# A change to a kernel

A Trainium2 kernel in raw Bass. Each change is traced through the code before it is run; then its result is given, and at the end why.

## The inputs

From the reference program:

~~~python
kernel_name = 'mk_gnn_preln_d4_gnn_r8_20fe96'
~~~

The reference program's inputs, by name, type and shape:

~~~text
x: float32 [6250, 128]
src: int32 [106250]
dst: int32 [106250]
L0_gnn_mlp_w1: float32 [256, 64]
L0_gnn_mlp_b1: float32 [64]
L0_gnn_mlp_w2: float32 [64, 1]
L0_gnn_mlp_b2: float32 [1]
L0_gnn_conv_w: float32 [128, 128]
L0_gnn_conv_b: float32 [128]
L1_gnn_W1: float32 [128, 256]
L1_gnn_b1: float32 [256]
L1_gnn_W2: float32 [256, 128]
L1_gnn_b2: float32 [128]
L2_gnn_Wm1: float32 [128, 256]
L2_gnn_bm1: float32 [256]
L2_gnn_Wm2: float32 [256, 128]
L2_gnn_bm2: float32 [128]
L2_gnn_Wn1: float32 [256, 256]
L2_gnn_bn1: float32 [256]
L2_gnn_Wn2: float32 [256, 128]
L2_gnn_bn2: float32 [128]
L3_gnn_W0: float32 [128, 128]
L3_gnn_b0: float32 [128]
L3_gnn_W1: float32 [128, 128]
L3_gnn_b1: float32 [128]
L3_gnn_W2: float32 [128, 128]
L3_gnn_b2: float32 [128]
~~~

## The kernel

This version passes the check below. Parts that the changes do not touch are left out, as marked.

~~~python
import concourse.bass as bass
from concourse import mybir
from contextlib import ExitStack
P = 128
N = 6250
E = 106250
D = 128
MH = 64
HID = 256
EPS = 1e-5
WIN_SHIFT = 7
NW = -(-N // P)
# ... lines 13 to 16 left out
STEPS = T + NW - 1
S = 4
# ... lines 19 to 22 left out
KEYS = 3
NORMS = 4
GROUPS = -(-STEPS // S)
KPAD = TPAD
# ... lines 27 to 33 left out
assert KPAD >= GROUPS * S and 1 << WIN_SHIFT == P
# ... lines 35 to 40 left out
RUN = 1024
RUN_TILES = RUN // P
RUNS = -(-E // RUN)
SLOTS = RUNS - 1
RA = RUNS // S
COLS = RUNS * RUN_TILES
SCATTERS = COLS // S
DUMP = (1 << SRC_BITS) - 1
HALVES = ((0, 25), (25, DB))
HALF_C = 25
AR = 5
LAYERS = 6
EARLY = [[], [], []]
UNITS = []
for n, (w0, w1) in enumerate(SETS):
    UNITS += [(0, SPARE + n, 0, DB, "spare")] + [(0, w, 0, DB, "whole") for w in range(w0, w1)]
    UNITS += [(1, w, c0, c1, "early") for b0, b1, c0, c1 in EARLY[n] for w in range(b0, b1)]
LATE_C = {w: max((c1 for one in EARLY for b0, b1, c0, c1 in one if b0 <= w < b1), default=0) for w in range(DB)}
for q in range(1, LAYERS):
    UNITS += [(q, SPARE, 0, DB, "spare")]
    UNITS += [(q, w, LATE_C[w], DB, "late") if q == 1 and LATE_C[w] else (q, w, 0, DB, "whole") for w in range(DB)]
FIRST = {q: UNITS.index((q, SPARE, 0, DB, "spare")) for q in range(LAYERS)}
# ... lines 63 to 68 stand in the diff
    if value > 0:
        eng.wait_ge(sem, value)
def pipeline(count, stages):
    for at in range(count + max(lag for lag, _ in stages)):
        for lag, stage in stages:
            if 0 <= at - lag < count:
                stage(at - lag)
def build(nc, a, out):
    f32, i32, bf16, f16 = mybir.dt.float32, mybir.dt.int32, mybir.dt.bfloat16, mybir.dt.float16
    ALU, ACT, AX = mybir.AluOpType, mybir.ActivationFunctionType, mybir.AxisListType
    ENG = mybir.EngineType
    table = nc.dram_tensor("table", (NW * P, MH + D), f32, kind="Internal").ap()
    h_rows = nc.dram_tensor("h_rows", (GROUPS, P, S * D), f32, kind="Internal").ap()
    low_list = nc.dram_tensor("low_list", (KPAD, P), bf16, kind="Internal").ap()
    edge_list = [nc.dram_tensor(n, (TPAD, P), i32, kind="Internal").ap() for n in ("src_list", "dst_list")]
    key_list = nc.dram_tensor("key_list", (KPAD, P), f32, kind="Internal").ap()
    adj = nc.dram_tensor("adj", (BLOCKS * P << ROW_BITS, 1), f16, kind="Internal").ap()
    adj_rows = adj.rearrange("(w p r) o -> w p (r o)", p=P, r=1 << ROW_BITS)
    with ExitStack() as ctx, ExitStack() as early:
        def sb(name, shape, dt=f32, at=ctx):
            return at.enter_context(nc.sbuf_tensor(name, shape, dt))
        def sem(name):
            return ctx.enter_context(nc.semaphore(name))
# ... lines 92 to 128 left out
        key_row = room[:, 0:KEYS * RUN].rearrange("p (r t e) -> p r t e", r=KEYS, t=RUN_TILES)
        assert KEYS * RUN <= DB * P // 2
# ... lines 131 to 134 left out
        w_down = {n: sb("w_" + n, [P, 2, D]) for n in ("L1_gnn_W2", "L2_gnn_Wm2", "L2_gnn_Wn2")}
        b_row = {n: sb("b_" + n, [P, D]) for n in ("L0_gnn_conv_b", "L1_gnn_b2", "L2_gnn_bm2", "L2_gnn_bn2",
                                                   "L3_gnn_b0", "L3_gnn_b1", "L3_gnn_b2")}
        b_col = {n: sb("b_" + n, [P, 2]) for n in ("L1_gnn_b1", "L2_gnn_bm1", "L2_gnn_bn1")}
        b_mlp1 = sb("b_mlp1", [P, MH])
        w_mlp2 = sb("w_mlp2", [P, MH])
        b_mlp2 = sb("b_mlp2", [P, 1])
        half_b2 = sb("half_b2", [P, 1])
        src_of = sb("src_of", [P, KPAD], i32, early)
        local_dst = sb("local_dst", [P, KPAD], f32, early)
        window_of = sb("window_of", [P, KPAD], i32, early)
        weight = sb("weight", [P, KPAD], f32, early)
        tile_of = sb("tile_of", [P, TC], i32, early)
        dst_mlp = sb("dst_mlp", [P, NB, PARTS, MH], bf16, early)
        key = sb("key", [P, KPAD], f32, early)
        chunk_of = sb("chunk_of", [P, KPAD], f32, early)
# ... lines 151 to 165 stand in the diff
        in_sets = sb("in_sets", [P, EARLIER, TC], f32, early)
        in_sets_p = sb("in_sets_p", [P, EARLIER], f32, early)
        last_window_i = sb("last_window_i", [P, TC], i32, early)
        last_window = sb("last_window", [P, TC], f32, early)
        last_step = sb("last_step", [P, TC], f32, early)
        tile_iota = sb("tile_iota", [P, TC], f32, early)
        new_weight = sb("new_weight", [P, 2, S], f32, early)
        rest = sb("rest", [P, 2, S], f32, early)
        weight_parts = sb("weight_parts", [P, 2, S, PARTS + 1], bf16, early)
        logit = sb("logit", [P, 2, S], f32, early)
        tanh_half = sb("tanh_half", [P, 2, S], f32, early)
        h = sb("h", [P, NB, D], f32, early)
        with ExitStack() as first:
            step_iota = sb("step_iota", [P, KPAD], f32, first)
            window_f = sb("window_f", [P, KPAD], f32, first)
            under_rows = sb("under_rows", [P, RING * S * (MH + D) - 2 * KPAD], f32, first)
            lists = sb("lists", [P, 2, TC, P], i32, first)
            carried = sb("carried", [P, SLOTS * RUN_TILES], f32, first)
            spare_row = sb("spare_row", [P, SLOTS, RUN_TILES], f32, first)
# ... lines 185 to 205 left out
        early.close()
# ... lines 207 to 219 left out
        zero16 = slot_of[:, :, :].rearrange("p w j -> p (w j)").bitcast(f16)
        rows_i = lists[:, :, :, :]
        spot = acc.ap().rearrange("p b d -> p (b d)")
        REACHED = TC * KPAD // 2
        reached = spot[:, 0:REACHED].bitcast(bf16).rearrange("p (c k) -> p c k", c=TC)
        rows_f = spot[:, 0:2 * TC * P].rearrange("p (e c j) -> p e c j", e=2, c=TC)
        rows_s = rows_f.bitcast(i32)
        low_i = spot[:, 2 * TC * P:3 * TC * P].bitcast(i32).rearrange("p (c j) -> p c j", c=TC)
        low_b = spot[:, 3 * TC * P:3 * TC * P + TC * P // 2].bitcast(bf16).rearrange("p (c j) -> p c j", c=TC)
        rows_n = rows_f
        src_i, dst_i = (rows_n[:, e, :, :].rearrange("p c j -> p (c j)").bitcast(i32) for e in range(2))
        src_mlp = spot[:, REACHED:REACHED + NW * MH].rearrange("p (b m) -> p b m", b=NW)
        assert 3 * TC * P + TC * P // 2 <= REACHED and REACHED + NW * MH <= NB * D
        ps = ctx.enter_context(nc.psum_tensor("ps", [P, 4096], f32))
        BANK = 512
# ... lines 235 to 241 stand in the diff
            "p r h (s t c) -> p r h s t c", s=S // 2, t=PARTS)
        ps_node_t = ps[:, 0:2 * BANK].rearrange("p (r n) -> p r n", r=2)
        ps_node = ps[:, 2 * BANK:4 * BANK].rearrange("p (r b d) -> p r b d", r=2, b=MB)
        ps_tile_halves = ps[:, 4 * BANK:6 * BANK].rearrange("p (h k) -> p h k", h=2)[:, :, 0:KPAD // 2]
        ps_tile_t = ps[:, 6 * BANK:6 * BANK + TC]
        ps_needed = ps[:, 7 * BANK:7 * BANK + EARLIER]
        ps_edges = ps[:, 4 * BANK:4 * BANK + 2 * TC * P].rearrange("p (e k) -> p e k", e=2)
        ps_changes = ps[:, 4 * BANK:6 * BANK].rearrange("p (h k) -> p h k", h=2)[:, :, 0:KPAD // 2]
        ps_runs = ps_changes
        ps_keys = ps[:, 4 * BANK:4 * BANK + KPAD]
        ps_carry_b = ps[:, 6 * BANK:6 * BANK + SLOTS]
        ps_carry_p = ps[:, 7 * BANK:7 * BANK + 1]
        ps_sum = [ps[:, k * BANK:k * BANK + PARTS * D] for k in range(3)]
        ps_turn = ps[:, 3 * BANK:3 * BANK + 2 * D].rearrange("p (n d) -> p n d", n=2)
        ps_up = ps[:, 4 * BANK:4 * BANK + 2 * D].rearrange("p (h d) -> p h d", h=2)
        ps_down = ps[:, 5 * BANK:5 * BANK + D]
# ... lines 258 to 263 left out
        LAYER = [GCN1, MESSAGE, UPDATE, GCN3A, GCN3B, GCN3C]
# ... lines 265 to 267 left out
        iotas = sem("iotas")
        prep = sem("prep")
# ... lines 270 to 314 left out
        in_sets_set = sem("in_sets_set")
        combined = sem("combined")
        spared = sem("spared")
        needed_counted = sem("needed_counted")
        needed_set = sem("needed_set")
        rows_n_set = sem("rows_n_set")
        nat_turned = sem("nat_turned")
        nat_set = sem("nat_set")
        nat_changes = sem("nat_changes")
        changed_set = sem("changed_set")
        runs_counted = sem("runs_counted")
        keys_set = sem("keys_set")
        keys_turned = sem("keys_turned")
        key_rows_set = sem("key_rows_set")
        keys_stored = sem("keys_stored")
        key_row_in = [sem(f"key_row_in{j}") for j in range(KEYS)]
# ... lines 331 to 336 stand in the diff
        gathered = [sem(f"gathered{j}") for j in range(RING)]
        onehots = sem("onehots")
        rows_kept = [sem(f"rows_kept{j}") for j in range(RING)]
        rows_back = [sem(f"rows_back{j}") for j in range(RING)]
        low_in = [sem(f"low_in{j}") for j in range(LOW)]
        low_turned = sem("low_turned")
        spread = sem("spread")
        picking = sem("picking")
        picked = sem("picked")
        measured = sem("measured")
        degrees_set = sem("degrees_set")
        summed = sem("summed")
        added = sem("added")
        e_turned = sem("e_turned")
        e_turned_sb = sem("e_turned_sb")
        e_dst = sem("e_dst")
# ... lines 353 to 373 left out
        d_root = sem("d_root")
        d_own = sem("d_own")
        out_set = sem("out_set")
        out_stored = sem("out_stored")
        NODE_LOADS = 5
        LOADS = len(w_conv) + len(w_up) + len(w_down) + 1 + len(b_row) + 2 * len(b_col)
        STEPS_READ = 8
        CLEARING = 20
        block = ctx.enter_context(nc.Block())
        def node_blocks(i):
            return i * MB, min((i + 1) * MB, NW)
        def rows_gathered(eng, g):
            eng.wait_ge(gathered[g % RING], 16 * S * (g // RING + 1))
        def counted(g):
            return range(COLS * g // GROUPS, COLS * (g + 1) // GROUPS)
        def runs_begun(g):
# ... lines 390 to 395 stand in the diff
        def windows(g, engine):
            at = window_of[READ_FROM:READ_FROM + 1, bass.ds(g * S, S)]
            return nc.values_load_multi_w_load_instructions(
                at, engines=[engine], min_val=0, max_val=NW - 1,
                skip_runtime_bounds_check_because="a step's window is at most the last one, as the merge path has it")[1]
        def pieces_of(c0, c1, kind):
            if kind in ("spare", "whole"):
                return HALVES
            return ((c0, c1),) if c1 - c0 <= HALF_C else ((c0, (c0 + c1) // 2), ((c0 + c1) // 2, c1))
        PIECES = [(u, c0, c1) for u, (q, w, u0, u1, kind) in enumerate(UNITS) if kind != "spare" or q == 0
                  for c0, c1 in pieces_of(u0, u1, kind)]
        PIECE = {(u, c0): n for n, (u, c0, c1) in enumerate(PIECES)}
        LAST_PIECE = {u: n for n, (u, c0, c1) in enumerate(PIECES)}
        SPARE_PIECES = {}
        for n, (u, c0, c1) in enumerate(PIECES):
            if UNITS[u][4] == "spare":
# ... lines 412 to 419 left out
        def _(sp):
# ... lines 421 to 456 left out
            for g in range(GROUPS):
                rows_gathered(sp, g)
                sp.dma_start(h_rows[g].rearrange("p (s d) -> p s d", s=S), rows_0[:, g % RING, :, MH:MH + D]).then_inc(rows_kept[g % RING], 16)
                for n in runs_begun(g + 3) if g + 3 < GROUPS else ():
# ... lines 461 to 465 left out
            for j in range(RING):
                sp.wait_ge(rows_kept[j], 16 * len(range(j, GROUPS, RING)))
            sp.wait_ge(inverses_split, 1)
            for g in range(GROUPS):
# ... lines 470 to 472 left out
                after(sp, summed, GROUPS + g - RING + 1 if g >= RING else 0)
                sp.dma_start(rows[:, g % RING, :, :].rearrange("p s d -> p (s d)"), h_rows[g]).then_inc(rows_back[g % RING], 16)
            sp.wait_ge(added, GROUPS * S)
            for n, (u, c0, c1) in enumerate(PIECES):
                q, w, u0, u1, kind = UNITS[u]
                if kind == "spare" and c0 == 0:
# ... lines 479 to 481 left out
                    else:
                        sp.wait_ge(needed_set, 1)
                        at_least = sp.value_load(needed[0:1, w - SPARE:w - SPARE + 1], min_val=16 * RUN_TILES, max_val=16 * SCATTERS)
# ... lines 485 to 498 left out
                sp.dma_start(out[b * P:b * P + rows_here, :], x[0:rows_here, b, :]).then_inc(out_stored, 16)
            sp.wait_ge(node_table_stored, 32 * MC)
            sp.wait_ge(low_stored, 16)
            sp.wait_ge(lists_stored, 32)
            sp.wait_ge(out_stored, 16 * DB)
        @block.gpsimd
        def _(pool):
            nc.gpsimd.iota(step_iota[:, :], [[1, KPAD]], base=0, channel_multiplier=0,
                           allow_small_or_imprecise_dtypes=True).then_inc(iotas, 1)
            nc.gpsimd.iota(tile_iota[:, :], [[P, TC]], base=0, channel_multiplier=1,
                           allow_small_or_imprecise_dtypes=True).then_inc(iotas, 1)
            nc.gpsimd.iota(window_iota[:, :], [[1, P]], base=0, channel_multiplier=0,
                           allow_small_or_imprecise_dtypes=True).then_inc(iotas, 1)
            nc.gpsimd.memset(ones[:, :], 1.0).then_inc(iotas, 1)
            pool.wait_ge(iotas, 4)
            nc.gpsimd.affine_select(out=ident[:, :], in_=ones[:, :], compare_op=ALU.is_equal, fill=0.0, base=0,
# ... lines 515 to 521 stand in the diff
            nc.gpsimd.tensor_copy(window_iota_b[:, :], window_iota[:, :]).then_inc(iotas, 1)
# ... lines 523 to 529 stand in the diff
            nc.gpsimd.iota(dump[:, :], [[1, S]], base=DUMP * P, channel_multiplier=1 << ROW_BITS).then_inc(iotas, 1)
            nc.gpsimd.iota(dump_f[:, :].rearrange("p (r i) -> p r i", i=S), [[0, RUN_TILES], [1, S]], base=DUMP * P, channel_multiplier=1 << ROW_BITS,
                           allow_small_or_imprecise_dtypes=True).then_inc(iotas, 1)
            nc.gpsimd.iota(spare_row[:, :, :], [[1, SLOTS], [0, RUN_TILES]], base=SPARE * P, channel_multiplier=0,
                           allow_small_or_imprecise_dtypes=True).then_inc(iotas, 1)
            nc.gpsimd.iota(chunk_iota[:, :, :], [[0, PARTS], [1, DB]], base=0, channel_multiplier=0,
                           allow_small_or_imprecise_dtypes=True).then_inc(iotas, 1)
            nc.gpsimd.memset(ones_b, 1.0).then_inc(iotas, 1)
            nc.gpsimd.memset(zero16, 0.0).then_inc(zero_set, 1)
            pool.wait_ge(tile_of_set, 1)
            pool.wait_ge(lists_stored, 32)
            for e in range(2):
                for c in range(TC):
                    nc.gpsimd.indirect_dma_start(out=rows_s[:, e, c, :], out_offset=None, in_=edge_list[e][:, :],
                                                 in_offset=bass.IndirectOffsetOnAxis(ap=tile_of[:, c:c + 1], axis=0)).then_inc(steps_in, 16)
            def gather(g):
# ... lines 546 to 551 left out
            def scatter(g):
                pool.wait_ge(deduped, g // RUN_TILES + 1)
# ... lines 554 to 560 left out
            for g in range(GROUPS):
# ... lines 562 to 566 left out
        def _(act):
# ... lines 568 to 582 left out
            def relu_nodes(i):
                b0, b1 = node_blocks(i)
                act.wait_ge(node_fed, i + 1)
                nc.scalar.activation(h[:, b0:b1, :], node_pre[:, i % 2, 0:b1 - b0, :], ACT.Relu).then_inc(h_set, 1)
            def copy_nodes(i):
# ... lines 588 to 590 left out
                nc.scalar.activation(node_t[:, i % 2, 0:(b1 - b0) * P], ps_node_t[:, i % 2, 0:(b1 - b0) * P], ACT.Relu).then_inc(node_turned_sb, 1)
            def take_first_part(i):
                b0, b1 = node_blocks(i)
                act.wait_ge(src_mlp_set, i + 1)
                nc.scalar.copy(dst_mlp[:, b0:b1, 0, :], ps_node[:, i % 2, 0:b1 - b0, MH:2 * MH]).then_inc(first_parts, 1)
            pipeline(MC, [(2, take_first_part), (0, relu_nodes), (0, copy_nodes)])
            def copy_onehot(g):
                act.wait_ge(e_turned, g + 1)
                after(act, e_dst, g - 1)
                nc.scalar.copy(onehot_t[:, g % 2], ps_onehot_t[:, g % 2]).then_inc(e_turned_sb, 1)
            def gelu_group(g):
                act.wait_ge(e_pre, g + 1)
                after(act, e_scaled, g - 1)
                nc.scalar.activation(gelu[:, g % 2], pre[:, g % 2], ACT.Gelu).then_inc(e_gelu, 1)
            def tanh_group(g):
                act.wait_ge(e_logit, g + 1)
                after(act, e_weight, g - 1)
                nc.scalar.activation(tanh_half[:, g % 2], logit[:, g % 2], ACT.Tanh, bias=half_b2[:, 0:1],
# ... lines 609 to 621 stand in the diff
                after(act, onehots, GROUPS + g - 1 if g > 1 else 0)
                for s in range(S):
                    k = g * S + s
                    last = nc.scalar.activation(distance[:, g % 2, s, :], window_iota[:, :], ACT.Abs, bias=local_dst[:, k:k + 1], scale=-1.0)
                last.then_inc(measured, 1)
            def weigh(g):
                act.wait_ge(picked, g + 1)
                act.wait_ge(measured, g + 1)
                after(act, summed, GROUPS + g - SUMS + 1 if g >= SUMS else 0)
                for s in range(S):
                    last = nc.scalar.activation(onehot[:, g % SUMS, s, :], distance[:, g % 2, s, :], ACT.Relu, bias=norm[:, g % NORMS, s:s + 1],
                                                scale=-4.0)
                last.then_inc(onehots, 1)
            act.wait_ge(inverses_split, 1)
            pipeline(GROUPS, [(0, measure), (1, weigh)])
            def scale_sums(i):
                b0, b1 = node_blocks(i)
                act.wait_ge(conv_fed, i + 1)
                for b in range(b0, b1):
                    last = nc.scalar.activation(node_pre[:, i % 2, b - b0, :], node_pre[:, i % 2, b - b0, :], ACT.Copy, scale=dinv[:, 0, b:b + 1])
# ... lines 642 to 650 left out
            def keep_norms(i):
                b0, b1 = node_blocks(i)
                act.wait_ge(conv_normed, i + 1)
                nc.scalar.activation(parts[0][:, b0:b1, 0, :], conv_norm[:, i % 2, 0:b1 - b0, :], ACT.Relu).then_inc(conv_first, 1)
                for b in range(b0, b1):
                    last = nc.scalar.activation(acc[:, b, :], conv_norm[:, i % 2, b - b0, :], ACT.Relu, scale=dinv[:, 1, b:b + 1])
                last.then_inc(conv_kept, 1)
            pipeline(MC, [(0, scale_sums), (3, keep_norms), (0, copy_sums), (2, take_roots)])
# ... lines 659 to 663 left out
            def copy_source(q, w):
# ... lines 665 to 667 left out
                if LAYER[q]["kind"] == "message":
                    nc.scalar.activation(source_t[:, 0, :], ps_turn[:, 0, :], ACT.Relu).then_inc(d_turned_sb, 1)
                    act.wait_ge(sourced, n + 1)
                    nc.scalar.activation(acc[:, w, :], source[:, 0, :], ACT.Relu).then_inc(acc_set, 1)
# ... lines 672 to 675 left out
            def relu_hidden(q, w):
                if "up" in LAYER[q]:
                    act.wait_ge(d_upped, uppings(q) + w + 1)
                    after(act, d_multiplied, q * DB + w)
                    for half in range(2):
                        last = nc.scalar.activation(hidden[:, half, :], ps_up[:, half, :], ACT.Relu,
                                                    bias=LAYER[q]["up_b"][:, half:half + 1])
# ... lines 683 to 696 left out
        def _(pe):
            pe.wait_ge(iotas, 18)
# ... lines 699 to 709 left out
            nc.tensor.matmul(ps_needed, ones[:, :], in_sets_p[:, :], start=True, stop=True).then_inc(needed_counted, 1)
# ... lines 711 to 733 left out
            pipeline(MC, [(0, turn_nodes), (1, multiply_nodes), (1, turn_steps)])
# ... lines 735 to 741 left out
            ends = dst_nat[:, RUN_TILES - 1:RUN_TILES - 1 + RUN_TILES * SLOTS:RUN_TILES]
# ... lines 743 to 753 left out
            for k in range(2):
                in_half = changed[:, k * (KPAD // 2):(k + 1) * (KPAD // 2)]
                nc.tensor.matmul(ps_runs[:, k, :], upto, in_half, start=True, stop=False)
                to, of = (t.rearrange("p (n t) -> p n t", t=RUN_TILES) for t in (ps_runs[:, k, :], in_half))
                for d in range(1, RUN_TILES):
                    nc.tensor.matmul(to[:, :, d:], ones_b, of[:, :, 0:RUN_TILES - d], start=False, stop=False)
# ... lines 760 to 762 left out
            for c in range(TC):
                last = nc.tensor.transpose(ps_keys[:, c * P:(c + 1) * P], key[:, c * P:(c + 1) * P], ident[:, :])
# ... lines 765 to 798 left out
            def sum_rows(g):
                pe.wait_ge(onehots, GROUPS + g + 1)
# ... lines 801 to 810 left out
            pipeline(GROUPS, [(4, sum_degrees), (1, dst_half), (0, turn_onehots)])
            add_no_degrees(False)
            pe.wait_ge(inverses_split, 1)
            pipeline(GROUPS, [(0, spread_inverses), (2, sum_rows)])
            pe.wait_ge(added, GROUPS * S)
# ... lines 816 to 831 left out
            pipeline(MC, [(0, turn_sums), (1, multiply_sums)])
            def add_sources(u, c0, c1):
                q, w, u0, u1, kind = UNITS[u]
                for c in range(c0, c1):
                    if c == u0:
                        after(pe, reduced, u - 2)
                    if q > 0 and kind == "spare":
# ... lines 839 to 846 left out
                        continue
# ... lines 848 to 852 left out
                    if kind == "early" and c in (u0, u1 - 2, u1 - 1):
# ... lines 854 to 856 left out
                    last = nc.tensor.matmul(ps_sum[u % 3], halves[:, n % AR, c - at, :],
                                            parts[q % 2][:, c, :, :].rearrange("p t d -> p (t d)"),
                                            start=(c == u0), stop=(kind in ("spare", "early") and c == u1 - 1))
# ... lines 860 to 927 left out
        def _(dve):
# ... lines 929 to 937 left out
            nc.vector.memset(key[:, COLS:KPAD], 0.0)
            nc.vector.memset(place[:, COLS:KPAD], 0)
# ... lines 940 to 943 left out
            dve.wait_ge(iotas, 18)
            link(nc.vector.scalar_tensor_tensor(last_step[:, :], last_window[:, :], float(NW - 1), tile_iota[:, :],
                                                ALU.min, ALU.add))
# ... lines 947 to 949 left out
            for n in range(EARLIER):
                last = nc.vector.tensor_scalar(in_sets[:, n, :], last_window[:, :], float(SETS[n][1]), None, ALU.is_lt)
            link(last)
            nc.vector.tensor_reduce(in_sets_p[:, :], in_sets[:, :, :], AX.X, ALU.add).then_inc(in_sets_set, 1)
            def node_stats_of(n):
# ... lines 955 to 961 left out
                nc.vector.tensor_scalar(node_rstd[:, b0:b1], node_moments[:, b0:b1, 1], EPS, None, ALU.add).then_inc(variances, 1)
# ... lines 963 to 981 left out
            link(nc.vector.tensor_scalar(needed[:, :], needed[:, :], float(16 * RUN_TILES), float(16 * RUN_TILES), ALU.mult, ALU.add))
# ... lines 983 to 989 left out
            def norm_nodes(i):
# ... lines 991 to 993 left out
                for b in range(b0, b1):
                    last = nc.vector.tensor_scalar(node_pre[:, i % 2, b - b0, :], x[:, b, :], node_moments[:, b, 0:1], node_rstd[:, b:b + 1],
                                                   ALU.subtract, ALU.mult)
                last.then_inc(node_fed, 1)
            def take_src(i):
                b0, b1 = node_blocks(i)
                dve.wait_ge(node_multiplied, i + 1)
                nc.vector.tensor_tensor(src_mlp[:, b0:b1, :], ps_node[:, i % 2, 0:b1 - b0, 0:MH],
                                        b_mlp1[:, :].unsqueeze(1).to_broadcast([P, b1 - b0, MH]), ALU.add).then_inc(src_mlp_set, 1)
# ... lines 1003 to 1016 left out
            def take_steps(i):
                if i == STEPS_READ:
                    dve.wait_ge(edges_turned, 1)
                    link(nc.vector.tensor_copy(src_of[:, :], ps_edges[:, 0, :]))
                    nc.vector.scalar_tensor_tensor(local_dst[:, :], window_f[:, :], -float(P), ps_edges[:, 1, :],
                                                   ALU.mult, ALU.add).then_inc(steps_set, 1)
            dve.wait_ge(node_weights_in, 16 * NODE_LOADS)
            pipeline(MC, [(2, take_src), (0, norm_nodes), (0, read_steps), (2, split_nodes), (3, take_steps)])
# ... lines 1025 to 1027 left out
            link(nc.vector.tensor_scalar(half_b2[:, :], b_mlp2[:, :], 0.5, None, ALU.mult))
            dve.wait_ge(nat_turned, 1)
            nc.vector.tensor_copy(key[:, :], ps_edges[:, 0, :])
# ... lines 1031 to 1034 left out
            of_runs = dst_nat[:, RUN_TILES:COLS].rearrange("p (n t) -> p n t", t=RUN_TILES)
            in_runs = carried[:, :].rearrange("p (n t) -> p n t", t=RUN_TILES)
            nc.vector.tensor_copy(carry_p[0:SLOTS, :], ps_carry_p[0:SLOTS, :])
            nc.vector.tensor_tensor(in_runs, of_runs, ps_carry_b.unsqueeze(2).to_broadcast([P, SLOTS, RUN_TILES]), ALU.is_equal)
            link(nc.vector.tensor_scalar(late[:, :], ps_carry_b, float(P * SETS[0][1]), None, ALU.is_ge))
            for n in range(1, EARLIER):
                link(nc.vector.scalar_tensor_tensor(late[:, :], ps_carry_b, float(P * SETS[n][1]), late[:, :], ALU.is_ge, ALU.add))
            link(nc.vector.scalar_tensor_tensor(spare_row[:, :, :], late[:, :].unsqueeze(2).to_broadcast([P, SLOTS, RUN_TILES]), float(P),
                                                spare_row[:, :, :], ALU.mult, ALU.add))
            link(nc.vector.tensor_tensor(spare_row[:, :, :], spare_row[:, :, :], of_runs, ALU.subtract))
            link(nc.vector.tensor_tensor(spare_row[:, :, :], spare_row[:, :, :], in_runs, ALU.mult))
            link(nc.vector.tensor_tensor(of_runs, of_runs, spare_row[:, :, :], ALU.add))
            nc.vector.tensor_copy(src_i[:, :], key[:, :])
# ... lines 1048 to 1053 left out
            link(nc.vector.tensor_scalar(src_i[:, :], src_i[:, :], DUMP * P, None, ALU.bitwise_and))
            def by_tile(t):
                return t[:, 0:COLS].rearrange("p (a i r) -> p a i r", i=S, r=RUN_TILES)
            def by_group(t):
                return t[:, 0:COLS].rearrange("p (a r i) -> p a i r", i=S, r=RUN_TILES)
            for half in range(0, RA, 7):
                last = nc.vector.tensor_tensor(by_group(place)[:, half:min(half + 7, RA)], by_tile(dst_i)[:, half:min(half + 7, RA)],
                                               by_tile(src_i)[:, half:min(half + 7, RA)], ALU.bitwise_or)
            link(last)
            for k in range(2):
                at = COLS - 1 - (1 - k) * S
                last = nc.vector.copy_predicated(place[:, at:at + 1], pad[:, k:k + 1], dump[:, S - 1:S])
            link(last)
            dve.wait_ge(runs_counted, 1)
            by_half = key[:, :].rearrange("p (h k) -> p h k", h=2)
            nc.vector.scalar_tensor_tensor(by_half, ps_runs, float(1 << ROW_BITS), by_half, ALU.mult, ALU.add).then_inc(keys_set, 1)
# ... lines 1070 to 1075 stand in the diff
                due[0] += 1
                n, r = t // RUN_TILES, t % RUN_TILES
# ... lines 1078 to 1089 stand in the diff
                    compare()
# ... lines 1091 to 1102 stand in the diff
                for s in range(S):
                    k = g * S + s
                    last = nc.vector.tensor_scalar(onehot_b[:, g % HELD, s, :], window_iota_b[:, :], local_dst[:, k:k + 1], None, ALU.is_equal)
                last.then_inc(onehots, 1)
                compare_for(g)
            def add_halves(g):
                dve.wait_ge(e_dst, g + 1)
                after(dve, e_gelu, g - 1)
                rows_gathered(dve, g)
                nc.vector.tensor_tensor(pre[:, g % 2], ps_mlp[:, g % 2, 0:S, :], rows_0[:, g % RING, :, 0:MH], ALU.add).then_inc(e_pre, 1)
            def reduce_logits(g):
                dve.wait_ge(e_gelu, g + 1)
                nc.vector.tensor_tensor(scaled[:, g % 2], gelu[:, g % 2], w_mlp2[:, :].unsqueeze(1).to_broadcast([P, S, MH]),
                                        ALU.mult).then_inc(e_scaled, 1)
                dve.wait_ge(e_scaled, g + 1)
                after(dve, e_tanh, g - 1)
                nc.vector.tensor_reduce(logit[:, g % 2], scaled[:, g % 2], AX.X, ALU.add).then_inc(e_logit, 1)
            def write_weights(g):
                dve.wait_ge(e_tanh, g + 1)
                now, left, split = new_weight[:, g % 2], rest[:, g % 2], weight_parts[:, g % 2]
                nc.vector.tensor_scalar(now, tanh_half[:, g % 2], 0.5, 0.5, ALU.mult, ALU.add).then_inc(splitting, 1)
                compare_for(g + 4, 1)
                dve.wait_ge(splitting, g * 4 + 1)
                nc.vector.tensor_copy(weight[:, g * S:(g + 1) * S], now)
                after(dve, summed, g - 1)
                nc.vector.tensor_copy(split[:, :, 0], now).then_inc(splitting, 1)
                compare_for(g + 4, 1)
                dve.wait_ge(splitting, g * 4 + 2)
                nc.vector.tensor_tensor(left, now, split[:, :, 0], ALU.subtract).then_inc(splitting, 1)
                compare_for(g + 4, 1)
                dve.wait_ge(splitting, g * 4 + 3)
                nc.vector.tensor_copy(split[:, :, 1], left).then_inc(splitting, 1)
                compare_for(g + 4, 1)
# ... lines 1136 to 1141 stand in the diff
                nc.vector.tensor_tensor(deg[:, :, 0], deg[:, :, 0], deg[:, :, part], ALU.add).then_inc(inverses, 1)
                dve.wait_ge(inverses, part)
            both = deg[:, :, 0:PARTS + 1:PARTS].rearrange("p b c -> p c b")
            nc.vector.tensor_scalar(deg_ok[:, :, :], both, 1.0, 0.0, ALU.add, ALU.is_gt)
            nc.vector.tensor_scalar(dinv[:, :, :], both, 1.0, 1e-30, ALU.add, ALU.max).then_inc(inverses, 1)
            dve.wait_ge(degree_roots, 1)
            nc.vector.reciprocal(dinv[:, :, :], dinv[:, :, :]).then_inc(inverses, 1)
            dve.wait_ge(inverses, PARTS + 1)
            nc.vector.tensor_tensor(dinv[:, :, :], dinv[:, :, :], deg_ok[:, :, :], ALU.mult).then_inc(inverses, 1)
            dve.wait_ge(inverses, PARTS + 2)
            link(nc.vector.tensor_copy(inv_parts[:, 0, :], dinv[:, 0, 0:DB]))
            link(nc.vector.tensor_tensor(inv_left[:, :], dinv[:, 0, 0:DB], inv_parts[:, 0, :], ALU.subtract))
            link(nc.vector.tensor_copy(inv_parts[:, 1, :], inv_left[:, :]))
            nc.vector.tensor_tensor(inv_parts[:, 2, :], inv_left[:, :], inv_parts[:, 1, :], ALU.subtract).then_inc(inverses_split, 1)
            nc.vector.tensor_scalar(carry_of[0:SLOTS, :], chunk_iota[0:SLOTS, 0, :], -float(P), carry_p[0:SLOTS, 0:1], ALU.mult, ALU.add)
            link(nc.vector.tensor_tensor(h[:, 0:NW, :], h[:, 0:NW, :], dinv[:, 0, 0:NW].unsqueeze(2).to_broadcast([P, NW, D]), ALU.mult))
            def turn_low(g):
                dve.wait_ge(low_in[g % LOW], 16 * (g // LOW + 1))
                after(dve, spread, g - 1)
                nc.vector.tensor_scalar(low_t[:, g % 2, :, :].rearrange("p s e -> p (s e)"), low_row[:, g % LOW, :], tile_iota[:, 0:1], None,
                                        ALU.is_equal).then_inc(low_turned, 1)
            def pick(g):
                j = g % 2
                dve.wait_ge(spread, g + 1)
                for s in range(S):
                    k = g * S + s
                    last = nc.vector.scalar_tensor_tensor(inv_all[:, s, :, :], chunk_iota[:, :, :], chunk_of[:, k:k + 1],
                                                          ps_inv[:, j, s // 2, s % 2, :, :], ALU.is_equal, ALU.mult,
                                                          accum_out=inv_src[:, j, s:s + 1])
                last.then_inc(picking, 1)
                dve.wait_ge(picking, g + 1)
                after(dve, onehots, GROUPS + g - NORMS + 1 if g >= NORMS else 0)
                nc.vector.tensor_tensor(norm[:, g % NORMS, :], inv_src[:, j, :], weight[:, g * S:(g + 1) * S], ALU.mult).then_inc(picked, 1)
            def add_products(g, window):
                dve.wait_ge(summed, GROUPS + g + 1)
                for s in range(S):
                    after(dve, added, g * S + s - 1)
                    to = (acc, h)[s % 2][:, bass.ds(window[s], 1), :].rearrange("p o d -> p (o d)")
                    nc.vector.tensor_tensor(to, to, products[:, g % SUMS, s, :], ALU.add).then_inc(added, 1)
            dve.wait_ge(cleared, NW)
            for g in range(GROUPS + SUMS):
                window = windows(g - SUMS, ENG.DVE) if g >= SUMS else None
                if g < GROUPS:
                    turn_low(g)
                if 0 < g <= GROUPS:
# ... lines 1187 to 1189 left out
            dve.wait_ge(added, GROUPS * S)
# ... lines 1191 to 1195 left out
            def add_sums(i):
                b0, b1 = node_blocks(i)
                after(dve, conv_turned, i - 1)
                nc.vector.tensor_tensor(node_pre[:, i % 2, 0:b1 - b0, :], acc[:, b0:b1, :], h[:, b0:b1, :], ALU.add).then_inc(conv_fed, 1)
            def add_result(i):
                b0, b1 = node_blocks(i)
                dve.wait_ge(conv_multiplied, i + 1)
                nc.vector.tensor_tensor(x[:, b0:b1, :], x[:, b0:b1, :], ps_node[:, i % 2, 0:b1 - b0, :], ALU.add).then_inc(conv_taken, 1)
# ... lines 1204 to 1210 left out
                nc.vector.tensor_scalar(rstd[:, :], moments[:, :, 1], EPS, None, ALU.add).then_inc(conv_variances, 1)
            def norm_result(i):
# ... lines 1213 to 1215 left out
                own(nc.vector.tensor_tensor(rstd[:, 0:b1 - b0], rstd[:, 0:b1 - b0], dinv[:, 1, b0:b1], ALU.mult))
                for b in range(b0, b1):
                    last = nc.vector.tensor_scalar(conv_norm[:, i % 2, b - b0, :], x[:, b, :], moments[:, b - b0, 0:1], rstd[:, b - b0:b - b0 + 1],
                                                   ALU.subtract, ALU.mult)
# ... lines 1220 to 1229 left out
            pipeline(MC, [(4, split_result), (0, add_sums), (3, norm_result), (2, add_result)])
            dve.wait_ge(conv_written, MC)
            dve.wait_ge(zeroed, 16 * (BLOCKS + 1))
            for w in range(DB):
                nc.vector.tensor_scalar(slot_of[0:SLOTS, w, :], window_iota_b[0:SLOTS, :], carry_of[0:SLOTS, w:w + 1], None,
                                        ALU.is_equal).then_inc(slotted, 1)
# ... lines 1236 to 1240 left out
            def normalize_block(w, into):
                step(nc.vector.bn_stats(stats_d[:, :], x[:, w, :]))
                step(nc.vector.bn_aggr(moments_d[:, :], stats_d[:, :]))
                nc.vector.tensor_scalar(rstd_d[:, :], moments_d[:, 1:2], EPS, None, ALU.add).then_inc(d_var, 1)
# ... lines 1245 to 1247 left out
                return nc.vector.tensor_scalar(into, x[:, w, :], moments_d[:, 0:1], rstd_d[:, 0:1], ALU.subtract, ALU.mult)
            def reduce_sum(u, into):
                nc.vector.tensor_reduce(into, ps_sum[u % 3].rearrange("p (t d) -> p d t", t=PARTS), AX.X, ALU.add).then_inc(reduced, 1)
# ... lines 1251 to 1266 left out
            def combine(k, u):
                for half, (c0, c1) in enumerate(HALVES):
# ... lines 1269 to 1272 left out
                    else:
                        dve.wait_ge(combined, 2 * k)
                        nc.vector.tensor_tensor(spare_sum[:, c0:c1, :], spare_sum[:, c0:c1, :], halves[:, n % AR, 0:c1 - c0, :],
                                                ALU.add).then_inc(combined, 1)
            def take_early(u):
# ... lines 1278 to 1280 left out
                step(nc.vector.scalar_tensor_tensor(acc[:, w, :], summed_f[:, :], dinv[:, 1, w:w + 1], acc[:, w, :], ALU.mult, ALU.add))
            def take_sums(u):
# ... lines 1283 to 1293 left out
                if kind == "message":
                    step(nc.vector.scalar_tensor_tensor(norm_d[:, :], summed_f[:, :], inv, acc[:, w, :], ALU.mult, ALU.add))
                    step(nc.vector.scalar_tensor_tensor(x[:, w, :], norm_d[:, :], 0.0, x[:, w, :], ALU.max, ALU.add))
                    normalize_block(w, source[:, 0, :]).then_inc(sourced, 1)
                else:
                    nc.vector.scalar_tensor_tensor(source[:, 0, :], summed_f[:, :], inv, acc[:, w, :], ALU.mult, ALU.add).then_inc(sourced, 1)
            def set_table(q, w):
# ... lines 1301 to 1308 left out
                if kind == "gcn1":
                    taken(nc.vector.tensor_scalar(table_d[:, :], ps_down, inv, None, ALU.mult))
                elif kind == "message":
                    taken(nc.vector.tensor_tensor(table_d[:, :], ps_down, b_row["L2_gnn_bm2"][:, :], ALU.add))
                elif kind == "update":
                    taken(nc.vector.tensor_tensor(x[:, w, :], x[:, w, :], ps_down, ALU.add))
                    step(nc.vector.tensor_tensor(x[:, w, :], x[:, w, :], b_row["L2_gnn_bn2"][:, :], ALU.add))
                    dve.wait_ge(acc_set, w + 1)
                    step(nc.vector.tensor_tensor(x[:, w, :], x[:, w, :], acc[:, w, :], ALU.add))
                    step(normalize_block(w, norm_d[:, :]))
                    step(nc.vector.tensor_scalar(table_d[:, :], norm_d[:, :], 0.0, inv, ALU.max, ALU.mult))
                elif kind == "gcn3":
                    taken(nc.vector.tensor_tensor(norm_d[:, :], ps_down, one["b"][:, :], ALU.add))
                    step(nc.vector.tensor_scalar(table_d[:, :], norm_d[:, :], 0.0, inv, ALU.max, ALU.mult))
                else:
                    taken(nc.vector.tensor_tensor(x[:, w, :], x[:, w, :], ps_down, ALU.add))
                    nc.vector.tensor_tensor(x[:, w, :], x[:, w, :], one["b"][:, :], ALU.add).then_inc(out_set, 1)
                    return
                if kind == "gcn1":
                    step(nc.vector.scalar_tensor_tensor(acc[:, w, :], table_d[:, :], inv, b_row["L1_gnn_b2"][:, :], ALU.mult, ALU.add))
                elif kind != "message":
                    step(nc.vector.tensor_scalar(acc[:, w, :], table_d[:, :], inv, None, ALU.mult))
# ... lines 1331 to 1357 left out
~~~

## The check

Each version is built for the chip and then run in the instruction-level simulator with its race detector on. The run must end, and the outputs must be finite and agree with the reference within bounds. A version can fail by a data race, a semaphore race, a deadlock, NaN or inf, wrong values, a read of memory that it has not written, or a refusal by the build. The simulator fills memory that was never written with NaN and refuses most reads of bytes that still belong to an earlier tile. The race detector takes semaphore waits and drains, with what follows from them, as order. Queue order serves between TensorE's matmuls and transposes, except in the row-tile case below; on another engine it does not order a compute instruction's write after an earlier compute instruction's read, whatever the distance. It also counts as data races, when nothing orders them, two engines on one PSUM bank and 32-partition quadrant, reads included; two matmuls from different row tiles of one tiling mode into one bank and quadrant; and two Pool instructions in which different Q7 cores both read or both write the same 16 partitions, the cores being counted from each operand's start partition. A wait on an engine's compute instruction covers its earlier compute instructions. Most reads of SBUF or PSUM bytes last written under another tensor's name are refused, padding included.

## Change 1, to the kernel above

~~~diff
--- before.py
+++ after.py
@@ -63,6 +63,8 @@
 UNIT_OF = {unit[:2]: u for u, unit in enumerate(UNITS) if unit[4] in ("whole", "late")}
 BATCH_SHIFT = 5
 BATCH = S * RUN_TILES
+CROSS = 6
+BEHIND = 16
 NOT_FIRST = 2 * RUN
 assert 1 << BATCH_SHIFT == S * RUN_TILES and RUNS % S == 0 and SLOTS <= P and DB <= DUMP and GROUPS * S <= KPAD and COLS <= KPAD
 def after(eng, sem, value):
@@ -151,15 +153,17 @@
         chunk_iota = sb("chunk_iota", [P, PARTS, DB], f32, early)
         inv_parts = sb("inv_parts", [P, PARTS, DB], bf16, early)
         inv_left = sb("inv_left", [P, DB], f32, early)
-        same = [sb(f"same{k}", [P, RUN_TILES - 1 + k, P], bf16, early) for k in range(2)]
+        same = [sb(f"same{k}", [P, CROSS - 1 + k, P], bf16, early) for k in range(2)]
+        apart = sb("apart", [P, RUN_TILES - 1, P], bf16, early)
         count = sb("count", [P, 2, BATCH], f32, early)
+        cross = sb("cross", [P, 2, BATCH], f32, early)
         keep = sb("keep", [P, BATCH], i32, early)
         dumped = sb("dumped", [P, BATCH], i32, early)
         dump = sb("dump", [P, S], i32, early)
         carry_p = sb("carry_p", [P, 1], f32, early)
         dump_f = sb("dump_f", [P, BATCH], f32, early)
         pad = sb("pad", [P, 2], i32, early)
-        first_weight = sb("first_weight", [P, RUN_TILES, P], bf16, early)
+        first_weight = sb("first_weight", [P, CROSS, P], bf16, early)
         window_iota = sb("window_iota", [P, P], f32, early)
         ident_b = sb("ident_b", [P, P], bf16, early)
         ones = sb("ones", [P, P], f32, early)
@@ -235,7 +239,7 @@
         products = ps[:, 0:SUMS * BANK].rearrange("p (r s d) -> p r s d", r=SUMS, s=S)
         ps_onehot_t = ps[:, 0:2 * BANK].bitcast(bf16).rearrange("p (r n) -> p r n", r=2)[:, :, 0:S * P].rearrange(
             "p r (s e) -> p r s e", s=S)
-        ps_weight = ps[:, 2 * BANK:4 * BANK].rearrange("p (t e) -> p t e", t=RUN_TILES)
+        ps_weight = ps[:, 2 * BANK:2 * BANK + CROSS * P].rearrange("p (t e) -> p t e", t=CROSS)
         ps_mlp = ps[:, 4 * BANK:6 * BANK].rearrange("p (r s m) -> p r s m", r=2, m=MH)
         ps_deg = ps[:, 6 * BANK:6 * BANK + NW * (PARTS + 1)]
         ps_inv = ps[:, 4 * BANK:8 * BANK].rearrange("p (r h n) -> p r h n", r=2, h=2)[:, :, :, 0:S // 2 * PARTS * DB].rearrange(
@@ -331,6 +335,9 @@
         deduped = sem("deduped")
         deduping = sem("deduping")
         compared = sem("compared")
+        distant = sem("distant")
+        crossed = sem("crossed")
+        cross_clear = sem("cross_clear")
         zeroed = sem("zeroed")
         zero_set = sem("zero_set")
         scattered = [sem(f"scattered{s}") for s in range(S)]
@@ -390,6 +397,7 @@
             return [t // RUN_TILES for t in counted(g) if t % RUN_TILES == 0]
         def load_keys(eng, n):
             after(eng, compared, RUN_TILES * (n - KEYS + 1))
+            after(eng, crossed, (RUN_TILES - CROSS) * (n - KEYS + 1))
             eng.dma_start(key_row[:, n % KEYS, :, :].rearrange("p t e -> p (t e)"),
                           key_list[n * RUN_TILES:(n + 1) * RUN_TILES, :].rearrange("t e -> (t e)").partition_broadcast(P)
                           ).then_inc(key_row_in[n % KEYS], 16)
@@ -515,7 +523,7 @@
                                     pattern=[[-1, P]], channel_multiplier=1).then_inc(iotas, 1)
             nc.gpsimd.affine_select(out=upto[:, :], in_=ones[:, :], compare_op=ALU.is_ge, fill=0.0, base=0,
                                     pattern=[[1, P]], channel_multiplier=-1).then_inc(iotas, 1)
-            nc.gpsimd.affine_select(out=first_weight[:, RUN_TILES - 1, :], in_=ones[:, :], compare_op=ALU.is_ge, fill=float(NOT_FIRST), base=0,
+            nc.gpsimd.affine_select(out=first_weight[:, CROSS - 1, :], in_=ones[:, :], compare_op=ALU.is_ge, fill=float(NOT_FIRST), base=0,
                                     pattern=[[1, P]], channel_multiplier=-1).then_inc(iotas, 1)
             pool.wait_ge(iotas, 7)
             nc.gpsimd.tensor_copy(ident_b[:, :], ident[:, :]).then_inc(iotas, 1)
@@ -523,7 +531,7 @@
             nc.gpsimd.affine_select(out=shift[:, :], in_=ident[:, :], compare_op=ALU.not_equal, fill=-1.0, base=1,
                                     pattern=[[-1, P]], channel_multiplier=1).then_inc(iotas, 1)
             nc.gpsimd.memset(corner, 0.0).then_inc(iotas, 1)
-            nc.gpsimd.memset(first_weight[:, 0:RUN_TILES - 1, :], 1.0).then_inc(iotas, 1)
+            nc.gpsimd.memset(first_weight[:, 0:CROSS - 1, :], 1.0).then_inc(iotas, 1)
             pool.wait_ge(iotas, 12)
             nc.gpsimd.affine_select(out=corner, in_=corner, compare_op=ALU.not_equal, fill=-1.0, base=1 - P,
                                     pattern=[[-P, P]], channel_multiplier=1).then_inc(iotas, 1)
@@ -609,13 +617,29 @@
                                      scale=0.5).then_inc(e_tanh, 1)
             act.wait_ge(weights_in, 16 * LOADS)
             act.wait_ge(steps_set, 1)
+            def compare_earlier(g):
+                for t in counted(g):
+                    n, r = t // RUN_TILES, t % RUN_TILES
+                    batch, i = n // S, n % S
+                    if r < CROSS:
+                        continue
+                    done = n * (RUN_TILES - CROSS) + r - CROSS
+                    act.wait_ge(key_row_in[n % KEYS], 16 * (n // KEYS + 1))
+                    after(act, deduped, batch - 1)
+                    after(act, crossed, done)
+                    nc.scalar.activation(apart[:, 0:r, :], key_row[:, n % KEYS, 0:r, :], ACT.Abs, bias=key[:, t:t + 1],
+                                         scale=-1.0).then_inc(distant, 1)
+                    act.wait_ge(distant, done + 1)
+                    nc.scalar.activation(apart[:, 0:r, :], apart[:, 0:r, :], ACT.Relu, bias=ones[:, 0:1], scale=-1.0,
+                                         accum_out=cross[:, batch % 2, r * S + i:r * S + i + 1]).then_inc(crossed, 1)
             def clear_sums(g):
                 if g == CLEARING:
                     act.wait_ge(low_stored, 16)
                     act.wait_ge(zero_set, 1)
                 if 0 <= g - CLEARING < NW:
                     nc.scalar.copy(acc[:, g - CLEARING, :], zero16[:, 0:D]).then_inc(cleared, 1)
-            pipeline(GROUPS, [(1, copy_onehot), (3, tanh_group), (2, gelu_group), (0, clear_sums)])
+            act.wait_ge(cross_clear, 1)
+            pipeline(GROUPS, [(1, copy_onehot), (3, tanh_group), (2, gelu_group), (0, clear_sums), (0, compare_earlier)])
             act.wait_ge(inverses, PARTS)
             nc.scalar.activation(dinv[:, :, :], dinv[:, :, :], ACT.Sqrt).then_inc(degree_roots, 1)
             def measure(g):
@@ -1070,6 +1094,7 @@
             dve.wait_ge(keys_turned, 1)
             nc.vector.tensor_copy(key_rows[:, :, :].rearrange("p c j -> p (c j)"), ps_keys).then_inc(key_rows_set, 1)
             link(nc.vector.tensor_copy(ps_weight, first_weight[:, :, :]))
+            nc.vector.memset(cross[:, :, :], 0.0).then_inc(cross_clear, 1)
             due = [0]
             def compare():
                 t = due[0]
@@ -1078,12 +1103,13 @@
                 batch, i = n // S, n % S
                 if r == 0:
                     dve.wait_ge(key_row_in[n % KEYS], 16 * (n // KEYS + 1))
+                r0 = 0 if r < CROSS else r
                 after(dve, compared, t - 1)
-                nc.vector.scalar_tensor_tensor(same[r % 2][:, 0:r + 1, :], key_row[:, n % KEYS, 0:r + 1, :], key[:, t:t + 1],
-                                               ps_weight[:, RUN_TILES - 1 - r:RUN_TILES, :], ALU.is_equal, ALU.mult,
+                nc.vector.scalar_tensor_tensor(same[r % 2][:, 0:r + 1 - r0, :], key_row[:, n % KEYS, r0:r + 1, :], key[:, t:t + 1],
+                                               ps_weight[:, CROSS - 1 - r + r0:CROSS, :], ALU.is_equal, ALU.mult,
                                                accum_out=count[:, batch % 2, r * S + i:r * S + i + 1]).then_inc(compared, 1)
-                if r == RUN_TILES - 1 and i == S - 1:
-                    dedupe(batch)
+                if t % BATCH == BEHIND and t > BATCH:
+                    dedupe(batch - 1)
             def compare_for(g, most=COLS):
                 stop = COLS * (min(g, GROUPS - 1) + 1) // GROUPS
                 for k in range(min(most, stop - due[0])):
@@ -1091,12 +1117,15 @@
             def dedupe(b):
                 of, at = count[:, b % 2], place[:, b * BATCH:(b + 1) * BATCH]
                 dve.wait_ge(compared, BATCH * (b + 1))
+                dve.wait_ge(crossed, (RUN_TILES - CROSS) * S * (b + 1))
+                nc.vector.tensor_tensor(of, of, cross[:, b % 2], ALU.add).then_inc(deduping, 1)
+                dve.wait_ge(deduping, b * 3 + 1)
                 nc.vector.tensor_scalar(keep[:, :], of, float(NOT_FIRST), -1.0, ALU.is_lt, ALU.mult)
                 nc.vector.scalar_tensor_tensor(dumped[:, :], of, float(NOT_FIRST), dump_f[:, :], ALU.is_ge, ALU.mult)
                 nc.vector.tensor_scalar(count16[:, b * BATCH:(b + 1) * BATCH], of, float(NOT_FIRST), None, ALU.min).then_inc(deduping, 1)
-                dve.wait_ge(deduping, b * 2 + 1)
+                dve.wait_ge(deduping, b * 3 + 2)
                 nc.vector.tensor_tensor(at, at, keep[:, :], ALU.bitwise_and).then_inc(deduping, 1)
-                dve.wait_ge(deduping, b * 2 + 2)
+                dve.wait_ge(deduping, b * 3 + 3)
                 nc.vector.tensor_tensor(at, at, dumped[:, :], ALU.bitwise_or).then_inc(deduped, 1)
             def write_onehots(g):
                 after(dve, summed, g - HELD + 1)
@@ -1136,6 +1165,7 @@
                 dve.wait_ge(splitting, g * 4 + 4)
                 nc.vector.tensor_tensor(split[:, :, 2], left, split[:, :, 1], ALU.subtract).then_inc(e_weight, 1)
             pipeline(GROUPS, [(4, write_weights), (3, reduce_logits), (2, add_halves), (0, write_onehots)])
+            dedupe(COLS // BATCH - 1)
             dve.wait_ge(degrees_set, 2)
             link(nc.vector.tensor_copy(deg[:, 0:NW, :], ps_deg.rearrange("p (w c) -> p w c", w=NW)))
             for part in range(1, PARTS):
~~~

### Trace

1. Hunks in order.
- `CROSS = 6`, `BEHIND = 16` are new constants.
- `same[k]` shrinks to `CROSS - 1 + k` rows. `apart` [P, 7, P] bf16 and `cross` [P, 2, 32] f32 are new. `first_weight` shrinks to 6 rows.
- `ps_weight` shrinks to 768 fp32 from bank 2.
- New semaphores: `distant`, `crossed`, `cross_clear`.
- `load_keys` also waits on `crossed`.
- Pool writes `first_weight` at `CROSS - 1` and `0:CROSS - 1`.
- ACT gains `compare_earlier`, which reads `key_row`, `key` and `ones` and writes `apart` and `cross`, plus a wait on `cross_clear`.
- DVE clears `cross`.
- `compare` uses `r0`, and `dedupe` moves to `t % BATCH == BEHIND`.
- `dedupe` waits on `crossed`, adds `cross`, and counts `deduping` in threes.
- A final `dedupe` follows the DVE pipeline.

2. Numbers. RUN_TILES = 8, RUNS = 104, COLS = 832, BATCH = 32, 26 batches. E / P gives 831 tiles and NW = 49. If `T` is that count (its line is left out), STEPS = 879 and GROUPS = 220, about 3.78 values of t per group.

3. Shapes and space. The row count `r + 1 - r0` is r + 1 for r ≤ 5 and 1 for r = 6, 7. `same[0]` has 5 rows (r = 4 needs 5) and `same[1]` has 6 (r = 5 needs 6). The weight slice is `0:6` at r = 5 and `5:6` at r = 6, 7. `apart[:, 0:7]` fits r = 7. SBUF per partition: −1024 (`same`) − 512 (`first_weight`) + 1792 + 256 = +512 bytes. The total cannot be formed from the printed lines.

4. Values. Previously r = 6 counted matches in rows 0..5 with weight 1 and in row 6 with the last weight row. Now DVE does row r with row 5 of `ps_weight`, and ACT sums Relu(1 − |key_t − key_row|) over rows 0..r−1. Both give the same total when keys are whole numbers. `key` is built from values copied out of `ps_edges` plus `ps_runs` times `1 << ROW_BITS`. Does bf16 in `apart` spoil it? 0 stays 0 and a distance ≥ 1 rounds to ≥ 1, so the indicator is exact. The Trainium skill, "ScalarE: Activation LUTs", lists relu and abs as present in every table set, with fp32 inside. Columns with r < 6 of `cross` keep the memset's 0, so the add is neutral there.

5. First reads on ACT. `key` is written by the op with `.then_inc(keys_set, 1)` and `cross` by the memset with `.then_inc(cross_clear, 1)`. The memset comes later on DVE, and `act.wait_ge(cross_clear, 1)` covers DVE's earlier instructions. `ones` is written on Pool under `iotas`; DVE did `dve.wait_ge(iotas, 18)` before the memset, so that order follows as well. `key_row` is guarded by `act.wait_ge(key_row_in[n % KEYS], 16 * (n // KEYS + 1))`.

6. Can `act.wait_ge(cross_clear, 1)` close a cycle? DVE reaches the memset before its pipeline, ahead of anything needing `copy_onehot`, `gelu_group` or `tanh_group`. `clear_sums` only fires from g = 20. No cycle at this point.

7. `apart` on ACT. `done` = 2n + r − 6 runs 0, 1, 2, … up to 207. The Abs waits `crossed ≥ done`, meaning the previous Relu has finished. The Relu waits `distant ≥ done + 1`. Both directions are held by semaphores.

8. `cross[:, b % 2]`. Batch b's writes wait `after(act, deduped, batch - 1)`. For batch 2 that is `deduped ≥ 1`, the last op of `dedupe(0)`, which comes after its read of slot 0. `dedupe(b)` waits `crossed ≥ 8(b + 1)`: 8 for b = 0 (runs 0..3, done 0..7) and 208 for b = 25. These match.

9. `count[:, b % 2]`, the write after the deferred read. `dedupe(0)` is issued after t = 48, and reads and writes `count[:, 0]`. Batch 2 first writes that slot at t = 64, after `after(dve, compared, 63)`. `compared ≥ 63` is met by compare t = 62, issued after `dedupe(0)`, and a wait covers the engine's earlier instructions. Closed by that wait.

10. `keep` and `dumped` across batches. `dedupe(b)` writes them after `deduping ≥ 3b + 1`, a later DVE op than the previous batch's reads. `deduping` rises by 3 per call, which matches 3b + 1..3b + 3. Calls fire at t = 48, 80, …, 816 for b = 0..24, and the final call gives b = 25. That makes 26 `deduped` increments, as before.

11. `key_row` reuse. The load of run n overwrites run n − 3 and waits `crossed ≥ 2(n − 2)`. For n = 3 that is 2, the two items of run 0; for n = 103 it is 202, the end of run 100. The Relu that counts follows the Abs that reads, so the read is covered.

12. Deadlock among ACT, DVE and SP? On DVE, `compare_for(g + 4, 1)` in `write_weights(at − 4)` runs up to four compares of group `at` first in tick `at`. `dedupe(0)` at t = 48 falls in group 12 (`counted(12)` = 45..48). It needs ACT's t = 31, in group 8 (30..33), done at the end of ACT tick 8, which needs only DVE ticks up to 8. The 17-step gap is about four groups, so DVE does not wait on a later ACT tick. ACT's wait `deduped ≥ 1` first arises at t = 70, group 18, after DVE's tick 12.

13. Key loads. SP loads the runs begun in group g + 3 after `rows_gathered(sp, g)`. Run 4 begins at t = 32, group 8, so it loads at SP g = 5 and waits `crossed ≥ 4`. That is t = 15, in group 4 (15..17), which is ACT tick 4. ACT tick 4 needs DVE tick 4 at most, with keys up to t = 17, run 2, already loaded. For run 103 (t = 824, group 217 or 218) the awaited t = 807 is in group 213, the same margin.

14. Pool. `scatter(g)` waits `deduped ≥ g // 8 + 1`, and each `dedupe` now comes 17 compares later, about 4.5 groups; the last comes after DVE's whole pipeline. If gathers stand behind scatters in Pool's loop with too small a lag, `rows_gathered(dve, g)` in `add_halves` and the SP key loads would wait on a scatter that waits on DVE. Batch b is deduped near group 8.46b + 12.7. The lines placing `scatter` against `gather` (562 to 566) and `RING` are left out, so this stays unsettled.

15. Weighing. Shapes, values, first reads and the buffer reuses each close on a quoted wait, and the semaphore counts agree at the first and last trips. The riskiest new access is the write of `count[:, b % 2]` after the deferred `dedupe`, closed by `after(dve, compared, t - 1)`. The residual risks are a cycle through Pool's unprinted scatter order, then 512 more bytes of SBUF. The printed lines show no fault, so the forecast is a pass.

Verdict before the run: it passes the check (chance of passing: 62 in 100).

### Result

The version passed the check. It also gave the right result on a Trainium2 chip.

## Why change 1 passed

A near version failed with a data race:

~~~text
PsumBankConflict: PSUM bank conflict (core 0): DVE WRITE(ps) and the earlier PE WRITE(ps) both use PSUM bank 6, partitions 0-31, and nothing orders them: the earlier instruction is PE instruction #223 and engine DVE is only synchronized with PE instructions through #222.
Prior Instruction I-18081 :  PE Matmult wait:S[zero_set]>=1 out=[dt.float32@ps_set+3072:[[4096, 128], [1, 196]]] in=[dt.bfloat16@slot_of_set:[[6272, 128], [1, 196]], dt.bfloat16@slot_of_set:[[6272, 128], [1, 128]]] start_tensor_calc=True stop_tensor_calc=False tile_size=(128, 128) tile_position=(0, 0)  update:S[degrees_set]++1
[cut]
~~~

From that version to this one:

~~~diff
--- before.py
+++ after.py
@@ -155,4 +155,5 @@
         inv_left = sb("inv_left", [P, DB], f32, early)
         same = [sb(f"same{k}", [P, CROSS - 1 + k, P], bf16, early) for k in range(2)]
+        apart = sb("apart", [P, RUN_TILES - 1, P], bf16, early)
         count = sb("count", [P, 2, BATCH], f32, early)
         cross = sb("cross", [P, 2, BATCH], f32, early)
@@ -239,6 +240,5 @@
         ps_onehot_t = ps[:, 0:2 * BANK].bitcast(bf16).rearrange("p (r n) -> p r n", r=2)[:, :, 0:S * P].rearrange(
             "p r (s e) -> p r s e", s=S)
-        ps_weight = ps[:, 6 * BANK + BANK // 2:8 * BANK].rearrange("p (t e) -> p t e", t=CROSS)
-        ps_distance = ps[:, 2 * BANK:4 * BANK].rearrange("p (t e) -> p t e", t=RUN_TILES)
+        ps_weight = ps[:, 2 * BANK:2 * BANK + CROSS * P].rearrange("p (t e) -> p t e", t=CROSS)
         ps_mlp = ps[:, 4 * BANK:6 * BANK].rearrange("p (r s m) -> p r s m", r=2, m=MH)
         ps_deg = ps[:, 6 * BANK:6 * BANK + NW * (PARTS + 1)]
@@ -628,8 +628,8 @@
                     after(act, deduped, batch - 1)
                     after(act, crossed, done)
-                    nc.scalar.activation(ps_distance[:, 0:r, :], key_row[:, n % KEYS, 0:r, :], ACT.Abs, bias=key[:, t:t + 1],
+                    nc.scalar.activation(apart[:, 0:r, :], key_row[:, n % KEYS, 0:r, :], ACT.Abs, bias=key[:, t:t + 1],
                                          scale=-1.0).then_inc(distant, 1)
                     act.wait_ge(distant, done + 1)
-                    nc.scalar.activation(ps_distance[:, 0:r, :], ps_distance[:, 0:r, :], ACT.Relu, bias=ones[:, 0:1], scale=-1.0,
+                    nc.scalar.activation(apart[:, 0:r, :], apart[:, 0:r, :], ACT.Relu, bias=ones[:, 0:1], scale=-1.0,
                                          accum_out=cross[:, batch % 2, r * S + i:r * S + i + 1]).then_inc(crossed, 1)
             def clear_sums(g):
~~~

The exposed place was PSUM. The near version kept the distances in `ps_distance` (banks 2 and 3) and moved `ps_weight` to `6 * BANK + BANK // 2:8 * BANK`, columns 3328 to 4095: the upper half of bank 6 and all of bank 7. `ps_deg` starts at `6 * BANK`, column 3072. The message's earlier instruction, I-18081, is a PE matmul at `ps_set+3072`, 196 columns wide, incrementing `degrees_set`. The DVE write is cut from the message; among the lines that differ only `ps_weight` reaches bank 6, and its one printed write is DVE's `tensor_copy(ps_weight, first_weight[:, :, :])`. DVE was ordered only through PE #222, and its printed `dve.wait_ge(degrees_set, 2)` comes after the pipeline.

Columns 3072 to 3267 and 3328 upward do not overlap, but the rule goes by bank and quadrant. The message states it, and the Trainium skill, "PSUM — Partial Sum Buffer", says a different address in the same bank and quadrant still collides and raises a hardware error. The near version on a chip: not run.

Here `ps_weight = ps[:, 2 * BANK:2 * BANK + CROSS * P]` takes columns 1024 to 1791, inside the earlier range, and `apart` holds the distances in SBUF. The new ACT instructions touch no PSUM, and `ps_weight` stays out of bank 6. `apart` is held by the waits on `crossed` and `distant`; the chip run gave the right result.

The trace in hindsight. Steps 7 to 13 carried the forecast: the waits on `apart`, `cross`, `count` and `key_row` recount correctly. One detail of step 13 is off: with GROUPS = 220, t = 824 falls in group 218, five groups after the awaited group 213, against four for run 4, so the margin is not the same but wider. The trace noted in step 1 that `ps_weight` starts at bank 2 but never checked its banks against PE's writes, the risk the near version exposed. Step 2 guessed `T` from a left-out line, and the group numbers in steps 12 to 14 rest on GROUPS = 220. Step 4 inferred whole-number keys from partly printed lines. The run settles the doubts of steps 3, 4 and 14: the space sufficed, the values agreed, and no cycle formed through Pool's `scatter` order.

To carry over. When a change needs new scratch space and a PSUM view is moved or resized to make room, list the 512-column banks the view touches and every other engine's access to those banks. Disjoint columns in one bank and quadrant still need a semaphore between the engines.
